# A change to a kernel

A Trainium2 kernel in raw Bass. Each change is traced through the code before it is run; then its result is given, and at the end why.

## The inputs

From the reference program:

~~~python
kernel_name = 'mk_xattn_ffn_d1_seqx_r4_959b85'
~~~

The reference program's inputs, by name, type and shape:

~~~text
x: float32 [4, 512, 256]
ctx_512: float32 [4, 1024, 128]
L0_xattn_Wk: float32 [256, 256]
L0_xattn_bk: float32 [256]
L0_xattn_Wq: float32 [256, 256]
L0_xattn_bq: float32 [256]
L0_xattn_Wv: float32 [256, 256]
L0_xattn_bv: float32 [256]
L0_xattn_Wck: float32 [128, 256]
L0_xattn_bck: float32 [256]
L0_xattn_Wcq: float32 [256, 256]
L0_xattn_bcq: float32 [256]
L0_xattn_Wcv: float32 [128, 256]
L0_xattn_bcv: float32 [256]
L0_xattn_Wp: float32 [256, 256]
L0_xattn_bp: float32 [256]
L0_ffn_router_scale: float32 [256]
L0_ffn_router_w: float32 [256, 8]
L0_ffn_gating_w: float32 [8, 2, 512, 256]
L0_ffn_linear_w: float32 [8, 512, 256]
L0_ffn_per_expert_scale: float32 [8]
~~~

## The kernel

This version passes the check below. Parts that the changes do not touch are left out, as marked.

~~~python
from contextlib import ExitStack
import numpy as np
import concourse.bass as bass
from concourse import mybir
F32 = mybir.dt.float32
BF16 = mybir.dt.bfloat16
I32 = mybir.dt.int32
ACT = mybir.ActivationFunctionType
ALU = mybir.AluOpType
AX = mybir.AxisListType
P = 128
B, T, C = 4, 512, 256
TC, CC = 1024, 128
H = 16
D = C // H
CH = C // P
QT = T // P
KS, KC = T // P, TC // P
GH = 4
NG = B * H // GH
VW = 32
E = 8
NSPLIT = 3
PAIR_ROWS = 6 * D
SHIFT_ROWS = NSPLIT
MASKED = -1.0e38
SCALE = float(D) ** -0.5
LN_EPS = 1e-5
RMS_EPS = 1e-6
def reached(eng, sem, count):
    if not (isinstance(count, int) and count <= 0):
        eng.wait_ge(sem, count)
ROOT_STEPS = 6
def root_input(dve, var, eps, root, step, done, scale=1.0):
    dve.wait_ge(step, done)
    dve.tensor_scalar(root[:, 0, :], var, scale, eps, ALU.mult, ALU.add).then_inc(step, 1)
def inverse_of_root(dve, root, out, step, done, root_ready, roots):
    dve.wait_ge(root_ready, roots)
    dve.reciprocal(out, root[:, 1, :]).then_inc(step, 1)
    dve.wait_ge(step, done + 1)
    dve.tensor_tensor(root[:, 2, :], out, out, ALU.mult).then_inc(step, 1)
    dve.wait_ge(step, done + 2)
    dve.tensor_tensor(root[:, 2, :], root[:, 2, :], root[:, 0, :], ALU.mult).then_inc(step, 1)
    dve.wait_ge(step, done + 3)
    dve.tensor_scalar(root[:, 2, :], root[:, 2, :], -0.5, 1.5, ALU.mult, ALU.add).then_inc(step, 1)
    dve.wait_ge(step, done + 4)
    dve.tensor_tensor(out, out, root[:, 2, :], ALU.mult).then_inc(step, 1)
    dve.wait_ge(step, done + 5)
def inverse_root(dve, var, eps, root, out, step, done, root_ready, roots, scale=1.0):
    root_input(dve, var, eps, root, step, done, scale)
    inverse_of_root(dve, root, out, step, done + 1, root_ready, roots)
def reached_apart(eng, sem, count, passed):
    if not (isinstance(count, int) and count <= 0):
        eng.wait_ge(sem, count)
        eng.sem_inc(passed, 1)
LAST_CTX_JOB = ("value", KS + 7)
JOBS = [("turn", 0), ("split", "kc", 0, 0), ("turn", 1), ("value", KS + 0), ("split", "kc", 1, 0), ("value", KS + 1),
        ("split", "q", 0, 0), ("value", KS + 2), ("split", "q", 1, 0), ("value", KS + 3),
        ("split", "kc", 0, 1), ("value", KS + 4), ("split", "k", 0, 0), ("value", KS + 5),
        ("split", "k", 1, 0), ("value", KS + 6), ("split", "kc", 1, 1), LAST_CTX_JOB, ("value", 0),
        ("split", "qc", 0, 0), ("value", 1), ("value", 2), ("split", "qc", 1, 0), ("value", 3)]
MEASURE_JOB, ROOT_JOB, NORM_JOB = ("value", KS + 3), ("split", "kc", 0, 1), ("value", KS + 5)
NS = sum(j[0] == "split" for j in JOBS)
NV = sum(j[0] == "value" for j in JOBS)
LN_STEPS = 2 * QT + ROOT_STEPS
S_PSUM, V_PSUM, PARTS = 5, 2, 5
V_RUN = 4
V_RUNS = NV // V_RUN
assert NS % S_PSUM == 0 and NS % PARTS == 0 and NV % V_RUN == 0 and NS % 2 == 0 and NV % V_PSUM == 0
def build_projections(nc, a, scr):
    with ExitStack() as ctx:
        def sb(name, shape, dt=F32):
            return ctx.enter_context(nc.sbuf_tensor(name, shape, dt))
        def sem(name):
            return ctx.enter_context(nc.semaphore(name))
        x_in = sb("x_in", [P, QT, C])
        ctx_in = sb("ctx_in", [P, TC])
        w_in = {n: sb(f"w_{n}", [P, CH, C]) for n in ("q", "k", "v", "qc")}
        wc_in = {n: sb(f"w_{n}", [P, C]) for n in ("kc", "vc")}
        b_col = {n: sb(f"b_{n}", [P, CH]) for n in ("q", "k", "qc", "kc")}
        b_row = {n: sb(f"b_{n}", [P, C]) for n in ("v", "vc")}
        ident = sb("ident_a", [P, P])
        stats = sb("stats_a", [P, QT, 6])
        mean_var = sb("mean_var_a", [P, QT, 2])
        rstd = sb("rstd_a", [P, QT])
        root = sb("root_a", [P, 3, QT])
        xn = sb("xn", [P, QT, C])
        xnT = sb("xnT", [P, CH, T])
        proj = sb("proj", [P, 2, T])
        rest = sb("rest", [P, 2, T])
        parts = sb("parts", [P, PARTS, NSPLIT, T], BF16)
        v_out = sb("v_out", [P, V_RUNS, H // GH, V_RUN, GH * D])
        ps_split = [ctx.enter_context(nc.psum_tensor(f"ps_split{i}", [P, T], F32)) for i in range(S_PSUM)]
        ps_value = [ctx.enter_context(nc.psum_tensor(f"ps_value{i}", [P, T], F32)) for i in range(V_PSUM)]
        ps_xT = ctx.enter_context(nc.psum_tensor("ps_xT", [P, T], F32))
        wc_loaded = sem("wc_loaded")
        w_loaded, b_loaded, x_loaded, ctx_loaded = sem("w_loaded"), sem("b_loaded"), sem("x_loaded"), sem("ctx_loaded")
        ident_ready = sem("ident_a_ready")
        ln_step, root_ready, xn_ready = sem("ln_step_a"), sem("root_a_ready"), sem("xn_ready")
        xT_ready, xT_copied = sem("xT_ready"), sem("xT_copied")
        split_mm, part1 = sem("split_mm"), sem("part1")
        rest1, part2, part3 = sem("rest1"), sem("part2"), sem("part3")
        part_stored = [sem(f"part_stored{i}") for i in range(PARTS)]
        value_mm, value_copied = sem("value_mm"), sem("value_copied")
        value_stored = [sem(f"value_stored{i}") for i in range(V_RUNS)]
        N_BIASES = 6
        dve_passed, sp_passed = sem("dve_passed_a"), sem("sp_passed_a")
        block = ctx.enter_context(nc.Block())
        @block.sync
        def _(sp):
            def load_ctx(b):
                sp.dma_start(ctx_in[:, :], a["ctxT"][b]).then_inc(ctx_loaded, 16)
            def load_x(b):
                sp.dma_start(x_in[:, :, :], a["x"][b].rearrange("(j p) c -> p j c", p=P)).then_inc(x_loaded, 16)
            load_x(0)
            load_ctx(0)
            for n, src in (("kc", "Wck"), ("vc", "Wcv")):
                sp.dma_start(wc_in[n][:, :], a[src]).then_inc(wc_loaded, 16)
            for n, src in (("q", "Wq"), ("k", "Wk"), ("v", "Wv"), ("qc", "Wcq")):
                sp.dma_start(w_in[n][:, :, :], a[src].rearrange("(c p) n -> p c n", p=P)).then_inc(w_loaded, 16)
            def body(b, last):
                if not last:
                    sp.wait_ge(xn_ready, b + 1)
                    load_x(b + 1)
                s = v = 0
                for job in JOBS:
                    if job[0] == "split":
                        _, dst, m, blk = job
                        reached_apart(sp, part3, b * NS + s + 1 + 2, sp_passed)
                        cols = slice(blk * T, (blk + 1) * T)
                        sp.dma_start(scr[dst][b, m * (P // D):(m + 1) * (P // D), :, :, cols].rearrange("h d p t -> (h d) p t"),
                                     parts[:, s % PARTS, :, :]).then_inc(part_stored[s % PARTS], 16)
                        s += 1
                    elif job[0] == "value":
                        v += 1
                        if v % V_RUN == 0:
                            reached_apart(sp, value_copied, b * NV + v + V_PSUM, sp_passed)
                            tiles = slice(job[1] + 1 - V_RUN, job[1] + 1)
                            sp.dma_start(scr["v"][b, :, :, tiles, :].rearrange("g p k f -> p g (k f)"),
                                         v_out[:, v // V_RUN - 1].rearrange("p g k f -> p g (k f)"))\
                              .then_inc(value_stored[v // V_RUN - 1], 16)
                    if job == LAST_CTX_JOB and not last:
                        sp.wait_ge(value_mm, b * NV + KC)
                        load_ctx(b + 1)
            with sp.Fori(0, B - 1) as b:
                body(b, False)
            body(B - 1, True)
            for i in range(PARTS):
                sp.wait_ge(part_stored[i], 16 * (B * (NS // PARTS) + 1))
            for i in range(V_RUNS):
                sp.wait_ge(value_stored[i], 16 * (B + 1))
        @block.gpsimd
        def _(pool):
            for q in part_stored:
                pool.sem_inc(q, 16)
            for n, src in (("q", "bq"), ("k", "bk"), ("qc", "bcq"), ("kc", "bck")):
                pool.dma_start(b_col[n][:, :], a[src]).then_inc(b_loaded, 16)
            for n, src in (("v", "bv"), ("vc", "bcv")):
                pool.dma_start(b_row[n][:, :], a[src].rearrange("(o n) -> o n", o=1).to_broadcast([P, C]))\
                    .then_inc(b_loaded, 16)
            pool.memset(ident[:, :], 0.0).then_inc(ident_ready, 1)
            pool.wait_ge(ident_ready, 1)
            pool.affine_select(out=ident[:, :], in_=ident[:, :], compare_op=ALU.not_equal, fill=1.0,
                               base=0, pattern=[[-1, P]], channel_multiplier=1).then_inc(ident_ready, 1)
        @block.scalar
        def _(act):
            act.sem_inc(part1, S_PSUM)
            act.sem_inc(xT_copied, 1)
            act.wait_ge(b_loaded, 16 * N_BIASES)
            def take_root(b):
                act.wait_ge(ln_step, b * LN_STEPS + 2 * QT + 1)
                act.activation(root[:, 1, :], root[:, 0, :], ACT.Sqrt).then_inc(root_ready, 1)
            def body(b, last):
                def second_part(s):
                    act.wait_ge(rest1, b * NS + s + 1 + 2)
                    act.activation(parts[:, s % PARTS, 1, :], rest[:, s % 2, :], ACT.Identity).then_inc(part2, 1)
                s = 0
                for job in JOBS:
                    if job[0] == "turn":
                        c = job[1]
                        act.wait_ge(xT_ready, b * CH + c + 1 + CH)
                        act.activation(xnT[:, c, :], ps_xT[:, :], ACT.Identity).then_inc(xT_copied, 1)
                    if job[0] != "split":
                        continue
                    bias = b_col[job[1]][:, job[2]:job[2] + 1]
                    act.wait_ge(split_mm, b * NS + s + 1)
                    act.wait_ge(rest1, b * NS + s + 1)
                    act.activation(proj[:, s % 2, :], ps_split[s % S_PSUM][:, :], ACT.Identity, bias=bias)
                    act.wait_ge(part_stored[s % PARTS], (b * (NS // PARTS) + s // PARTS + 1) * 16)
                    act.activation(parts[:, s % PARTS, 0, :], ps_split[s % S_PSUM][:, :], ACT.Identity, bias=bias)\
                       .then_inc(part1, 1)
                    if s:
                        second_part(s - 1)
                    if job == ROOT_JOB and not last:
                        take_root(b + 1)
                    s += 1
                second_part(NS - 1)
            take_root(0)
            with act.Fori(0, B - 1) as b:
                body(b, False)
            body(B - 1, True)
        @block.vector
        def _(dve):
            dve.sem_inc(rest1, 2)
            dve.sem_inc(part3, 2)
            dve.sem_inc(value_copied, V_PSUM)
            for q in value_stored:
                dve.sem_inc(q, 16)
            dve.wait_ge(b_loaded, 16 * N_BIASES)
            def measure(b):
                reached_apart(dve, x_loaded, (b + 1) * 16, dve_passed)
                for j in range(QT):
                    dve.bn_stats(stats[:, j, :], x_in[:, j, :]).then_inc(ln_step, 1)
                for j in range(QT):
                    reached_apart(dve, ln_step, b * LN_STEPS + j + 1, dve_passed)
                    dve.bn_aggr(mean_var[:, j, :], stats[:, j, :]).then_inc(ln_step, 1)
                root_input(dve, mean_var[:, :, 1], LN_EPS, root, ln_step, b * LN_STEPS + 2 * QT)
            def norm(b):
                inverse_of_root(dve, root, rstd[:, :], ln_step, b * LN_STEPS + 2 * QT + 1, root_ready, b + 1)
                dve.wait_ge(xT_ready, b * CH + CH)
                for j in range(QT):
                    ins = dve.tensor_scalar(xn[:, j, :], x_in[:, j, :], mean_var[:, j, 0:1], rstd[:, j:j + 1],
                                            ALU.subtract, ALU.mult)
                ins.then_inc(xn_ready, 1)
            def body(b, last):
                def third_part(s):
                    dve.wait_ge(part2, b * NS + s + 1)
                    dve.tensor_tensor(parts[:, s % PARTS, 2, :], rest[:, s % 2, :], parts[:, s % PARTS, 1, :],
                                      ALU.subtract).then_inc(part3, 1)
                s = v = 0
                for job in JOBS:
                    if job[0] == "split":
                        dve.wait_ge(part1, b * NS + s + 1 + S_PSUM)
                        dve.wait_ge(part3, b * NS + s + 1)
                        dve.tensor_tensor(rest[:, s % 2, :], proj[:, s % 2, :], parts[:, s % PARTS, 0, :],
                                          ALU.subtract).then_inc(rest1, 1)
                        if s:
                            third_part(s - 1)
                        s += 1
                    elif job[0] == "value":
                        dve.wait_ge(value_mm, b * NV + v + 1)
                        dve.wait_ge(value_stored[v // V_RUN], b * 16 + 16)
                        bias = b_row["v" if job[1] < KS else "vc"]
                        dve.tensor_tensor(v_out[:, v // V_RUN, :, v % V_RUN, :],
                                          ps_value[v % V_PSUM][:, 0:C].rearrange("p (g f) -> p g f", g=H // GH),
                                          bias[:, :].rearrange("p (g f) -> p g f", g=H // GH), ALU.add)\
                           .then_inc(value_copied, 1)
                        v += 1
                    if job == MEASURE_JOB and not last:
                        measure(b + 1)
                    if job == NORM_JOB and not last:
                        norm(b + 1)
                third_part(NS - 1)
            measure(0)
            norm(0)
            with dve.Fori(0, B - 1) as b:
                body(b, False)
            body(B - 1, True)
        @block.tensor
        def _(pe):
            pe.sem_inc(xT_ready, CH)
            pe.wait_ge(ident_ready, 2)
            pe.wait_ge(wc_loaded, 16 * len(wc_in))
            with pe.Fori(0, B) as b:
                pe.wait_ge(ctx_loaded, (b + 1) * 16)
                s = v = 0
                for job in JOBS:
                    if job[0] == "turn":
                        c = job[1]
                        if c == 0:
                            pe.wait_ge(xn_ready, b + 1)
                        pe.wait_ge(xT_copied, b * CH + c + 1)
                        for j in range(QT):
                            ins = pe.transpose(ps_xT[:, j * P:(j + 1) * P], xn[:, j, c * P:(c + 1) * P], ident[:, :])
                        ins.then_inc(xT_ready, 1)
                    if job[0] == "split":
                        _, name, m, blk = job
                        pe.wait_ge(part1, b * NS + s + 1)
                        out = ps_split[s % S_PSUM][:, :]
                        if name == "q" and m == 0:
                            pe.wait_ge(w_loaded, 16 * len(w_in))
                            pe.wait_ge(xT_copied, b * CH + CH + 1)
                        if name == "kc":
                            ins = pe.matmul(out, wc_in["kc"][:, m * P:(m + 1) * P], ctx_in[:, blk * T:(blk + 1) * T],
                                            start=True, stop=True)
                        else:
                            for c in range(CH):
                                ins = pe.matmul(out, w_in[name][:, c, m * P:(m + 1) * P], xnT[:, c, :],
                                                start=(c == 0), stop=(c == CH - 1))
                        ins.then_inc(split_mm, 1)
                        s += 1
                    elif job[0] == "value":
                        j = job[1]
                        pe.wait_ge(value_copied, b * NV + v + 1)
                        out = ps_value[v % V_PSUM][:, 0:C]
                        if j >= KS:
                            ins = pe.matmul(out, ctx_in[:, (j - KS) * P:(j - KS + 1) * P], wc_in["vc"][:, :],
                                            start=True, stop=True)
                        else:
                            for c in range(CH):
                                ins = pe.matmul(out, xnT[:, c, j * P:(j + 1) * P], w_in["v"][:, c, :],
                                                start=(c == 0), stop=(c == CH - 1))
                        ins.then_inc(value_mm, 1)
                        v += 1
STEPS = KS + KC
UNITS = 2 * GH * QT
SELF_UNITS = GH * QT
MAX_BANKS = 4
assert E == (NG - 2) // 2 + 1
PAIR_OF_ONES = float(np.uint32(0x3F803F80).view(np.float32))
ROWS = NSPLIT * GH * QT
LOAD_A = 16 * 12
LOAD_B = 16 * 13
Q_STACK = [0, 1, 2, 0, 1, 0]
K_STACK = [0, 0, 0, 1, 1, 2]
def units_of_step(k):
    if k < KS:
        return range(GH * k, GH * k + GH)
    return range(SELF_UNITS + 2 * (k - KS), SELF_UNITS + 2 * (k - KS) + 2)
def build_attention(nc, scr, y_all, experts):
    with ExitStack() as ctx:
        def sb(name, shape, dt=F32):
            return ctx.enter_context(nc.sbuf_tensor(name, shape, dt))
        def sem(name):
            return ctx.enter_context(nc.semaphore(name))
        q_self = [sb(f"q_self{i}", [P, GH, T], BF16) for i in range(2)]
        k_self = [sb(f"k_self{i}", [P, GH, T], BF16) for i in range(2)]
        q_cross = [sb(f"q_cross{i}", [P, GH, T], BF16) for i in range(2)]
        k_cross = [sb(f"k_cross{i}", [P, GH, TC], BF16) for i in range(2)]
        values_in = [sb(f"values_in{i}", [P, STEPS, GH * D]) for i in range(2)]
        values = [sb(f"values{i}", [P, STEPS, GH * VW]) for i in range(2)]
        ident = sb("ident_b", [P, P])
        ident_h = sb("ident_bh", [P, P], BF16)
        mask_q = sb("mask_q", [P, P], BF16)
        mask_k = sb("mask_k", [P, P], BF16)
# ... lines 336 to 343 left out
        ps_max = [ctx.enter_context(nc.psum_tensor(f"ps_max{i}", [P, TC], F32)) for i in range(2)]
        ps_score = [ctx.enter_context(nc.psum_tensor(f"ps_score{i}", [P, T], F32)) for i in range(2)]
        ps_sum = ctx.enter_context(nc.psum_tensor("ps_sum", [P, T], F32))
        ps_turn = ctx.enter_context(nc.psum_tensor("ps_turn", [P, T], F32))
        turn_h = ps_turn[:, :].bitcast(BF16)
        def max_bank(u):
            return ps_max[u % MAX_BANKS // 2][:, u % 2 * T:(u % 2 + 1) * T]
# ... lines 351 to 364 left out
        def groups(eng, group):
            group(0, 0, 1, False, True)
            with eng.Fori(0, (NG - 2) // 2) as i:
                group(i * 2 + 1, 1, i + 1, True, True)
                group(i * 2 + 2, 0, i + 2, True, True)
            group(NG - 1, 1, NG // 2, True, False)
        @block.sync
        def _(sp):
            def load_stack(dst, src, n, parts, loaded):
                rows = src.rearrange("b (g j) d p t -> (b g) p d j t", j=GH)
                for r, p in enumerate(parts):
                    sp.dma_start(dst[r * D:(r + 1) * D], rows[n, p]).then_inc(loaded, 16)
            def load_self(n, s):
                load_stack(q_self[s], scr["q"], n, Q_STACK, self_loaded[s])
                load_stack(k_self[s], scr["k"], n, K_STACK, self_loaded[s])
            def load_cross(n, s):
                load_stack(q_cross[s], scr["qc"], n, Q_STACK, cross_loaded[s])
                load_stack(k_cross[s], scr["kc"], n, K_STACK, cross_loaded[s])
                sp.dma_start(values_in[s][:, :, :], scr["v"].rearrange("b g p k f -> (b g) p k f")[n])\
                  .then_inc(cross_loaded[s], 16)
# ... lines 385 to 388 left out
            def load_weights(e, which):
                w, name = ((w_gate, "gating_w"), (w_down, "linear_w"))[which]
                m = w.shape[1] // E
                sp.dma_start(w[:, bass.ds(e * m, m)], a[name][:, bass.ds(e * m, m)]).then_inc(experts_loaded, 16)
            with sp.Fori(0, (NG - 2) // 2) as i:
                for s in range(2):
                    n = i * 2 + s
                    reached_apart(sp, summed, n * STEPS + KS, sp_passed)
                    load_self(n + 2, s)
                    reached_apart(sp, summed, n * STEPS + STEPS, sp_passed)
# ... lines 399 to 403 left out
        def _(pool):
# ... lines 405 to 416 left out
            def split_maxima(kind, n):
                at = (n * 2 + kind) * 3 + 4
                nm, rest, parts = neg_max[kind], neg_rest[kind], neg_parts[kind]
                reached_apart(pool, unit_max, n * UNITS + SELF_UNITS * (kind + 1), pool_passed)
                pool.tensor_copy(parts[:, 0, :], nm[:, :]).then_inc(split_step, 1)
                pool.wait_ge(split_step, at + 1)
                pool.tensor_tensor(rest[:, :], nm[:, :], parts[:, 0, :], ALU.subtract).then_inc(split_step, 1)
                reached_apart(pool, split_step, at + 2, pool_passed)
                pool.tensor_copy(parts[:, 1, :], rest[:, :]).then_inc(split_step, 1)
                pool.wait_ge(split_step, at + 3)
                pool.tensor_tensor(parts[:, 2, :], rest[:, :], parts[:, 1, :], ALU.subtract).then_inc(neg_split, 1)
            def send_rows(kind, n, slot):
                stack = (q_self, q_cross)[kind][slot]
                reached_apart(pool, rows_copied, n * 2 + kind + 1, pool_passed)
                pool.dma_start(stack[PAIR_ROWS:PAIR_ROWS + SHIFT_ROWS].rearrange("p j t -> p (j t)"),
                               shift_rows[kind][:, :]).then_inc((shift_self, shift_cross)[kind][slot], 16)
            def place_values(n, slot, k):
                reached_apart(pool, cross_loaded[slot], k * LOAD_B, pool_passed)
                reached_apart(pool, summed, n * STEPS - STEPS, pool_passed)
                pool.tensor_copy(values[slot][:, :, :].rearrange("p k (j f) -> p (k j) f", j=GH)[:, :, 1:1 + D],
                                 values_in[slot][:, :, :].rearrange("p k (j f) -> p (k j) f", j=GH))\
                    .then_inc(values_ready, 1)
            def add_cross(n):
                pool.wait_ge(scaled, n * 2 + 2)
                y = y_all[:, n, :, :]
                pool.tensor_tensor(y, y, y_cross[:, :, :, :].rearrange("p q j d -> p q (j d)"), ALU.add)\
                    .then_inc(y_added, 1)
            def group(n, slot, k, prev, nxt):
                send_rows(1, n, slot)
                if prev:
                    add_cross(n - 1)
                if nxt:
                    split_maxima(0, n + 1)
                    send_rows(0, n + 1, 1 - slot)
                    place_values(n + 1, 1 - slot, k + (slot == 1))
                    split_maxima(1, n + 1)
# ... lines 453 to 465 left out
        def _(act):
            def copy_rows(kind, n):
                act.wait_ge(rows_turned, n * 2 + kind + 1)
                act.activation(shift_rows[kind][:, :], turn_h[0:ROWS, 0:P], ACT.Copy).then_inc(rows_copied, 1)
            def copy_sums(kind, n):
                act.wait_ge(summed, n * STEPS + (STEPS if kind else KS))
                act.activation(sums[kind][:, :], ps_sum[:, :], ACT.Copy).then_inc(sums_copied, 1)
            def group(n, slot, k, prev, nxt):
                for step in range(STEPS):
                    off = step * P if step < KS else 0
                    reached(act, summed, n * STEPS + step - 1)
                    for h in range(GH):
# ... lines 478 to 481 left out
                    if step == 0:
                        copy_rows(1, n)
                        if prev:
                            copy_sums(1, n - 1)
                    if step == KS:
                        copy_sums(0, n)
                    if step == KS + 4 and nxt:
                        copy_rows(0, n + 1)
            copy_rows(0, 0)
# ... lines 491 to 493 left out
        def _(dve):
            def units(n, us):
                for u in us:
                    h, t = divmod(u % SELF_UNITS, QT)
                    kind = u // SELF_UNITS
                    scores = ps_max[u % 2][:, :] if kind else max_bank(u)[:, 0:(t + 1) * P]
                    dve.wait_ge(unit_ready, n * UNITS + u + 1)
                    dve.tensor_reduce(neg_max[kind][:, h * QT + t:h * QT + t + 1], scores,
                                      AX.X, ALU.max, negate=True).then_inc(unit_max, 1)
            def normalise(kind, n):
                t = ps_turn[:, :].rearrange("p (q j f) -> p q j f", q=QT, j=GH)
# ... lines 505 to 508 left out
                if kind:
                    reached(dve, y_added, n)
                    out = y_cross[:, :, :, :]
                else:
                    out = y_all[:, n, :, :].rearrange("p q (j d) -> p q j d", j=GH)
                dve.tensor_tensor(out, t[:, :, :, 1:1 + D], v.to_broadcast([P, QT, GH, D]), ALU.mult)\
                   .then_inc(scaled, 1)
            def group(n, slot, k, prev, nxt):
                for step in range(STEPS):
                    if nxt:
                        units(n + 1, units_of_step(step))
                    if step == 1 and prev:
                        normalise(1, n - 1)
                    if step == KS + 2:
                        normalise(0, n)
            units(0, range(SELF_UNITS))
# ... lines 525 to 530 left out
        def _(pe):
            def unit(n, u, slot):
                h, t = divmod(u % SELF_UNITS, QT)
                q = (q_self, q_cross)[u // SELF_UNITS][slot][0:PAIR_ROWS, h, t * P:(t + 1) * P]
                if u < SELF_UNITS:
                    reached(pe, unit_max, n * UNITS + (u - 3 if u >= MAX_BANKS else u // 2 - 1))
                    out = max_bank(u)
                    pe.matmul(out[:, 0:(t + 1) * P], q, k_self[slot][0:PAIR_ROWS, h, 0:(t + 1) * P],
                              start=True, stop=False)
                    pe.matmul(out[:, t * P:(t + 1) * P], ident_h[:, :], mask_q[:, :],
                              start=False, stop=True).then_inc(unit_ready, 1)
                    return
                before = u - SELF_UNITS
                reached(pe, unit_max, n * UNITS + (u - 1 if before >= 2 else SELF_UNITS - 2 + 2 * before))
                for c in range(TC // T):
                    ins = pe.matmul(ps_max[u % 2][:, c * T:(c + 1) * T], q,
                                    k_cross[slot][0:PAIR_ROWS, h, c * T:(c + 1) * T], start=True, stop=True)
                ins.then_inc(unit_ready, 1)
            def scores(n, step, h, slot):
# ... lines 550 to 552 left out
                out = ps_score[h % 2]
                if step < KS:
                    off = step * P
                    pe.matmul(out[:, off:T], k_self[slot][0:last, h, off:off + P], q_self[slot][0:last, h, off:T],
                              start=True, stop=False)
                    ins = pe.matmul(out[:, off:off + P], ident_h[:, :], mask_k[:, :], start=False, stop=True)
                else:
                    off = (step - KS) * P
                    ins = pe.matmul(out[:, :], k_cross[slot][0:last, h, off:off + P], q_cross[slot][0:last, h, :],
                                    start=True, stop=True)
                ins.then_inc(scores_ready, 1)
            def weigh(n, step, slot):
                off = step * P if step < KS else 0
                first = step in (0, KS)
                last = step in (KS - 1, STEPS - 1)
                if first:
                    reached(pe, sums_copied, n * 2 + (1 if step else 0))
                pe.wait_ge(probs_ready, (n * STEPS + step + 1) * GH)
                for h in range(GH):
                    ins = pe.matmul(ps_sum[h * VW:(h + 1) * VW, off:T], values[slot][:, step, h * VW:(h + 1) * VW],
                                    probs[step % 2][:, h, off:T], start=first, stop=last, tile_position=(0, h * VW))
                ins.then_inc(summed, 1)
            def turn_rows(kind, n):
                if kind:
                    pe.wait_ge(rows_copied, n * 2 + 1)
                else:
                    reached(pe, scaled, n * 2 - 1)
                reached_apart(pe, neg_split, n * 2 + kind + 1, pe_passed)
                pe.transpose(turn_h[0:ROWS, 0:P], neg_parts[kind][:, :, :].rearrange("p s j -> p (s j)"),
                             ident_h[:, :]).then_inc(rows_turned, 1)
            def turn_sums(kind, n):
                if kind:
                    if not (isinstance(n, int) and n == NG - 1):
                        pe.wait_ge(rows_copied, n * 2 + 4)
                    else:
                        pe.wait_ge(scaled, n * 2 + 1)
                else:
                    pe.wait_ge(rows_copied, n * 2 + 2)
                    reached(pe, scaled, n * 2)
# ... lines 592 to 595 left out
            def group(n, slot, k, prev, nxt):
                for step in range(STEPS):
# ... lines 598 to 601 left out
                    if step == 1:
                        pe.wait_ge(values_ready, n + 1)
                    if step == KS:
                        pe.wait_ge(shift_cross[slot], k * 16)
                        if nxt:
                            pe.wait_ge(cross_loaded[1 - slot], (k + (slot == 1)) * LOAD_B)
                    if not nxt:
                        fill = ((), (), (), ())
                    elif step < KS:
                        fill = tuple((u,) for u in units_of_step(step))
                    else:
                        u0, u1 = units_of_step(step)
                        fill = ((u0,), (), (u1,), ())
# ... lines 615 to 622 left out
                    if step == 0:
                        turn_rows(1, n)
                    elif step == KS + 4 and nxt:
                        turn_rows(0, n + 1)
                    if step == 1 and prev:
                        turn_sums(1, n - 1)
                    if step == KS + 2:
                        turn_sums(0, n)
            pe.wait_ge(consts, 4)
# ... lines 632 to 642 left out
TOPK = 2
HID = 512
HC = HID // P
NT = B * T // P
SLOT_TILES = NT * TOPK + E - 1
DUMP = B * T
def build_router_inputs(nc, a, y_all, x2_rows, out_rows, logits):
    with ExitStack() as ctx:
        def sb(name, shape, dt=F32):
            return ctx.enter_context(nc.sbuf_tensor(name, shape, dt))
        def sem(name):
            return ctx.enter_context(nc.semaphore(name))
# ... lines 655 to 673 left out
        ps_T = [ctx.enter_context(nc.psum_tensor(f"ps_T{i}", [P, T], F32)) for i in range(CH)]
        ps_o = [[ctx.enter_context(nc.psum_tensor(f"ps_proj{s}{i}", [P, 2, C], F32)) for i in range(QT // 2)]
                for s in range(2)]
        ps_l = ctx.enter_context(nc.psum_tensor("ps_logits", [P, NT, E], F32))
# ... lines 678 to 685 left out
        N_LOADS = 4
        ROWS_STEPS = 2 * QT
        sp_passed = sem("sp_passed_c")
        block = ctx.enter_context(nc.Block())
        def batches(eng, body):
            with eng.Fori(0, B // 2) as i:
                for s in range(2):
                    body(i * 2 + s, s, i + 1)
        @block.sync
        def _(sp):
            for b in range(B):
# ... lines 697 to 699 left out
                if b == 0:
                    sp.dma_start(wp[:, :, :], a["Wp"].rearrange("(c p) n -> p c n", p=P)).then_inc(loaded, 16)
                    sp.dma_start(wr[:, :, :], a["router_w"].rearrange("(c p) e -> p c e", p=P)).then_inc(loaded, 16)
                    sp.dma_start(router_scale[:, :], a["router_scale"]).then_inc(loaded, 16)
                    sp.dma_start(bp_row[:, :], a["bp"].rearrange("(o n) -> o n", o=1).to_broadcast([P, C]))\
                      .then_inc(loaded, 16)
            sp.wait_ge(consts, 3)
            for rows in (x2_rows, out_rows):
                sp.dma_start(rows[DUMP:DUMP + P], zero_rows[:, :]).then_inc(spare_stored, 16)
            def store_x1(b, s, k):
                reached_apart(sp, x1_ready, b + 1 + 2, sp_passed)
                sp.dma_start(out_rows[bass.ds(b * T, T)].rearrange("(j p) c -> p j c", p=P),
                             x1[:, bass.ds(b * QT, QT), :]).then_inc(x1_stored, 16)
            def store_x2(b, s, k):
                reached_apart(sp, x2_ready, b + 1, sp_passed)
                sp.dma_start(x2_rows[bass.ds(b * T, T)].rearrange("(j p) c -> p j c", p=P), x2[s][:, :, :])\
                  .then_inc(x2_stored[s], 16)
# ... lines 717 to 723 left out
        def _(pool):
# ... lines 725 to 730 left out
            def add_bias(b, s, k):
                pool.wait_ge(x_loaded[s], k * 16)
                rows = x1[:, bass.ds(b * QT, QT), :]
                pool.tensor_tensor(rows, rows, bp_row[:, :].rearrange("p (o c) -> p o c", o=1).to_broadcast([P, QT, C]),
                                   ALU.add).then_inc(x_biased, 1)
            batches(pool, add_bias)
        @block.scalar
        def _(act):
            act.sem_inc(T_copied, CH)
            def copy_turned(n, s, k):
                for c in range(CH):
                    act.wait_ge(T_ready, n * CH + c + 1 + 2 * CH)
                    act.wait_ge(products, 2 * n + 2)
                    act.activation(turned[s][:, c, :], ps_T[c][:, :], ACT.Identity).then_inc(T_copied, 1)
# ... lines 745 to 758 left out
        def _(dve):
# ... lines 760 to 767 left out
            def add_and_measure(b, s, k):
                dve.wait_ge(x_biased, b + 1)
                for i in range(QT // 2):
                    dve.wait_ge(products, 2 * b + i + 1 + 4)
                    rows = x1[:, b * QT + 2 * i:b * QT + 2 * i + 2, :]
                    ins = dve.tensor_tensor(rows, ps_o[s][i][:, :, :], rows, ALU.add)
                ins.then_inc(x1_ready, 1)
                dve.wait_ge(x1_ready, b + 1 + 2)
# ... lines 776 to 780 left out
            def norm(b, s, k):
# ... lines 782 to 789 left out
                for j in range(QT):
                    dve.wait_ge(squared, b * QT + j + 1)
                    dve.tensor_tensor_reduce(squares[:, :], x2[s][:, j, :], x2[s][:, j, :], 1.0, 0.0, ALU.mult,
                                             ALU.add, square_sum[:, b * QT + j:b * QT + j + 1]).then_inc(squared, 1)
            for b in range(B):
                add_and_measure(b, b % 2, b // 2 + 1)
# ... lines 796 to 804 left out
            dve.tensor_tensor(logits[:, :, :], ps_l[:, :, :],
                              rms_scaled[:, :].rearrange("p (i o) -> p i o", o=1).to_broadcast([P, NT, E]), ALU.mult)\
               .then_inc(logits_ready, 1)
        @block.tensor
        def _(pe):
            pe.sem_inc(T_ready, 2 * CH)
            pe.sem_inc(products, 4)
            pe.wait_ge(consts, 3)
            def turn(src, n):
                for c in range(CH):
                    pe.wait_ge(T_copied, n * CH + c + 1)
                    for j in range(QT):
                        ins = pe.transpose(ps_T[c][:, j * P:(j + 1) * P], src[:, j, c * P:(c + 1) * P], ident[:, :])
                    ins.then_inc(T_ready, 1)
            def multiply(out, n, s, weights):
                pe.wait_ge(T_copied, (n + 2) * CH)
                for j in range(QT):
                    for c in range(CH):
                        ins = pe.matmul(out(j), turned[s][:, c, j * P:(j + 1) * P], weights[:, c, :],
                                        start=(c == 0), stop=(c == CH - 1))
                    if j % 2:
                        ins.then_inc(products, 1)
            with pe.Fori(0, B // 2) as i:
                for s in range(2):
                    pe.wait_ge(y_copied, i * 2 + s + 1)
                    turn(y_in[s], i * 2 + s)
                pe.wait_ge(loaded, 16 * N_LOADS)
                for s in range(2):
# ... lines 833 to 835 left out
            with pe.Fori(0, B // 2) as i:
                for s in range(2):
                    pe.wait_ge(x2_ready, i * 2 + s + 1)
                    turn(x2[s], i * 2 + s + B)
                for s in range(2):
                    multiply(lambda j: ps_l[:, bass.ds((i * 2 + s) * QT + j, 1), :].rearrange("p o e -> p (o e)"),
                             i * 2 + s + B, s, wr_scaled)
LOWEST = -3.0e38
WHOLE = 1.5 * 2.0 ** 23
def build_routing(nc, a, logits, slot_row, slot_weight, tile_expert):
    with ExitStack() as ctx:
        def sb(name, shape, dt=F32):
            return ctx.enter_context(nc.sbuf_tensor(name, shape, dt))
        def sem(name):
            return ctx.enter_context(nc.semaphore(name))
# ... lines 851 to 866 left out
        over = sb("over", [P, E, NT])
        tiles = sb("tiles", [P, E])
        before = sb("before", [P, E, E])
        first_tile = sb("first_tile", [P, E])
# ... lines 871 to 880 left out
        earlier = sb("earlier", [P, P], BF16)
# ... lines 882 to 888 left out
        ps_place = ctx.enter_context(nc.psum_tensor("ps_place", [P, NT, E], F32))
        ps_count = ctx.enter_context(nc.psum_tensor("ps_count", [P, NT, E], F32))
        ps_slots = ctx.enter_context(nc.psum_tensor("ps_slots", [P, 2, SLOT_TILES], F32))
# ... lines 892 to 894 left out
        N_CONSTS = 11
        block = ctx.enter_context(nc.Block())
        @block.sync
        def _(sp):
            sp.dma_start(per_expert[:, :], a["per_expert_scale"].rearrange("(o n) -> o n", o=1).to_broadcast([P, E]))\
              .then_inc(loaded, 16)
        @block.gpsimd
        def _(pool):
            done = [0]
            def const(ins):
                done[0] += 1
                ins.then_inc(consts, 1)
                pool.wait_ge(consts, done[0])
# ... lines 908 to 914 left out
            for t, pattern, base, per_row in ((tile_128, [[P, NT]], 0, 0), (slot_tile, [[1, SLOT_TILES]], 0, 0),
                                              (order, [[-1, E]], E, 0), (column, [[1, P]], 0, 0),
                                              (token, [[P, NT]], 1, 1), (dump, [[0, 1]], DUMP + 1, 1)):
                const(pool.iota(t[:, :], pattern, base=base, channel_multiplier=per_row,
                                allow_small_or_imprecise_dtypes=True))
            assert done[0] == N_CONSTS
        @block.scalar
        def _(act):
            act.wait_ge(shifted_ready, 1)
            act.activation(probs[:, :, :], shifted[:, :, :], ACT.Exp).then_inc(exp_ready, 1)
        @block.vector
        def _(dve):
            done = [0]
            def link(ins):
                done[0] += 1
                ins.then_inc(step, 1)
                dve.wait_ge(step, done[0])
            def along(t, n):
                return t[:, :].rearrange("p (i o) -> p i o", o=1).to_broadcast([P, NT, n])
            def per_tile(t, n):
                return t[:, :].rearrange("p (o e) -> p o e", o=1).to_broadcast([P, NT, n])
            full = [P, NT, E]
            link(dve.tensor_reduce(top[:, :], logits[:, :, :], AX.X, ALU.max))
# ... lines 938 to 940 left out
            for k in range(TOPK):
# ... lines 942 to 944 left out
                if k == 0:
                    link(dve.scalar_tensor_tensor(others[:, :, :], chosen[0][:, :, :], LOWEST, logits[:, :, :],
                                                  ALU.mult, ALU.add))
                    link(dve.tensor_reduce(top[:, :], others[:, :, :], AX.X, ALU.max))
                    link(dve.tensor_tensor(work[:, :, :], others[:, :, :], along(top, E), ALU.is_equal))
            dve.tensor_tensor(either_h[:, :, :], chosen[0][:, :, :], chosen[1][:, :, :], ALU.add).then_inc(either_ready, 1)
            link(dve.tensor_tensor(either[:, :, :], chosen[0][:, :, :], chosen[1][:, :, :], ALU.add))
            dve.wait_ge(loaded, 16)
# ... lines 953 to 1004 left out
        def _(pe):
# ... lines 1006 to 1008 left out
            for i in range(NT - 1):
                n = NT - 1 - i
                pe.matmul(ps_place[:, i + 1:NT, :], ones_h[:, :], either_h[:, i:i + 1, :].to_broadcast([P, n, E]),
                          start=False, stop=(n == 1))
            pe.matmul(ps_count[:, :, :], ones_h[:, :], either_h[:, :, :], start=True, stop=True).then_inc(placed, 1)
            for k in range(TOPK):
                pe.wait_ge(onehot_ready, (k + 1) * 3)
# ... lines 1016 to 1019 left out
def build_experts(nc, x2_rows, out_rows, slot_row, slot_weight, tile_expert, w_gate, w_down,
                  experts_loaded):
    with ExitStack() as ctx:
        def sb(name, shape, dt=F32):
            return ctx.enter_context(nc.sbuf_tensor(name, shape, dt))
        def sem(name):
            return ctx.enter_context(nc.semaphore(name))
# ... lines 1027 to 1036 left out
        ps_gate = [[ctx.enter_context(nc.psum_tensor(f"ps_gate{i}{j}", [P, HID], F32)) for j in range(2)]
                   for i in range(2)]
        ps_xT = ctx.enter_context(nc.psum_tensor("ps_xT_e", [P, CH, P], F32))
        ps_hT = ctx.enter_context(nc.psum_tensor("ps_hT", [P, HC, P], F32))
        ps_y = [ctx.enter_context(nc.psum_tensor(f"ps_y{i}", [P, C], F32)) for i in range(2)]
# ... lines 1042 to 1050 left out
        LAST = SLOT_TILES - 1
        assert LAST % 2 == 0
        def each_tile(eng, body):
            body(0, 0, 1)
            body(1, 1, 1)
            with eng.Fori(1, LAST // 2) as i:
                body(i * 2, 0, i + 1)
                body(i * 2 + 1, 1, i + 1)
            body(LAST, 0, LAST // 2 + 1)
        @block.gpsimd
        def _(pool):
# ... lines 1062 to 1066 left out
            def gather(t, s, k):
                reached(pool, x_turned, t - 1)
                reached_apart(pool, gathered[s], k * 16 - 16, pool_passed)
                pool.tensor_copy(rows_in[:, s, :], slot_row[:, bass.ds(t, 1)]).then_inc(rows_set, 1)
                reached_apart(pool, rows_set, t + 1, pool_passed)
                pool.indirect_dma_start(x_in[s][:, :], None, x2_rows, bass.IndirectOffsetOnAxis(rows_in[:, s, :], 0))\
                    .then_inc(gathered[s], 16)
            def add_back(t, s, k):
                reached_apart(pool, added, t * 16, pool_passed)
                pool.tensor_copy(rows_out[:, s, :], slot_row[:, bass.ds(t, 1)]).then_inc(rows_back_set, 1)
                pool.wait_ge(rows_back_set, t + 1)
                reached_apart(pool, y_ready, t + 1, pool_passed)
                pool.indirect_dma_start(out_rows, bass.IndirectOffsetOnAxis(rows_out[:, s, :], 0), y_out[s][:, :], None,
                                        compute_op=ALU.add).then_inc(added, 16)
            gather(0, 0, 1)
            gather(1, 1, 1)
# ... lines 1083 to 1095 left out
        def _(act):
            def tile(t, s, k):
                act.wait_ge(x_turned, t + 1)
                reached(act, gates_ready, (t - 1) * 2)
                act.activation(xT[s][:, :, :], ps_xT[:, :, :], ACT.Copy).then_inc(x_copied, 1)
                act.wait_ge(gates_ready, t * 2 + 1)
                reached(act, hidden_ready, t - 1)
                act.activation(gelu[s][:, :], ps_gate[s][0][:, :], ACT.Gelu_apprx_tanh).then_inc(gelu_ready, 1)
            each_tile(act, tile)
# ... lines 1105 to 1122 left out
            def turn_x(t, s, k):
                pe.wait_ge(gathered[s], k * 16)
                reached(pe, x_copied, t)
                for c in range(CH):
                    ins = pe.transpose(ps_xT[:, c, :], x_in[s][:, c * P:(c + 1) * P], ident[:, :])
                ins.then_inc(x_turned, 1)
            def expert(t):
                return pe.value_load(tile_expert[0:1, bass.ds(t, 1)], min_val=0, max_val=E - 1)
            def gate(t, s, j, e):
                if j == 0:
                    pe.wait_ge(x_copied, t + 1)
                    reached(pe, hidden_ready, t - 1)
                for c in range(CH):
                    ins = pe.matmul(ps_gate[s][j][:, :], xT[s][:, c, :],
                                    w_gate[:, bass.ds(e * (CH * 2 * HID) + (c * 2 + j) * HID, HID)],
                                    start=(c == 0), stop=(c == CH - 1))
                ins.then_inc(gates_ready, 1)
            def turn_hidden(t, s, k):
                pe.wait_ge(hidden_ready, t + 1)
                reached(pe, h_copied, t)
                for c in range(HC):
                    ins = pe.transpose(ps_hT[:, c, :], hidden[s][:, c * P:(c + 1) * P], ident[:, :])
                ins.then_inc(h_turned, 1)
            def down(t, s, e):
                pe.wait_ge(h_copied, t + 1)
                reached(pe, y_ready, t - 1)
                for c in range(HC):
                    ins = pe.matmul(ps_y[s][:, :], hiddenT[s][:, c, :],
                                    w_down[:, bass.ds(e * (HC * C) + c * C, C)], start=(c == 0), stop=(c == HC - 1))
                ins.then_inc(down_ready, 1)
            def tile(t, s, k, more=2):
                e_next = expert(t + 1) if more > 0 else None
                e = expert(t)
                if more > 0:
                    gate(t + 1, 1 - s, 0, e_next)
                turn_hidden(t, s, k)
                if more > 1:
                    turn_x(t + 2, s, k + 1)
                if more > 0:
                    gate(t + 1, 1 - s, 1, e_next)
                down(t, s, e)
# ... lines 1164 to 1178 left out
def build_program(nc, a, out_rows):
    scr = {n: nc.dram_tensor(f"scr_{n}", [B, H, D, NSPLIT, TC if n == "kc" else T], BF16).ap()
           for n in ("q", "k", "qc", "kc")}
    scr["v"] = nc.dram_tensor("scr_v", [B, H // GH, P, STEPS, GH * D], F32).ap()
    x2_rows = nc.dram_tensor("x2_rows", [DUMP + P, C], F32).ap()
    with ExitStack() as ctx:
        def sb(name, shape, dt=F32):
            return ctx.enter_context(nc.sbuf_tensor(name, shape, dt))
# ... lines 1187 to 1193 left out
        experts_loaded = ctx.enter_context(nc.semaphore("experts_loaded"))
# ... lines 1195 to 1200 left out
def kernel(**inputs):
# ... lines 1202 to 1204 left out
    def columns(v):
        return v.reshape(-1, P).T
# ... lines 1207 to 1215 left out
    for name, v in laid.items():
        v = np.ascontiguousarray(v)
        arrays[f"in_{name}"] = v
        args[name] = nc.dram_tensor(f"in_{name}", v.shape, mybir.dt.from_np(v.dtype), kind="ExternalInput").ap()
    out = nc.dram_tensor("out_rows", [DUMP + P, C], F32, kind="ExternalOutput").ap()
# ... lines 1221 to 1224 left out
~~~

## The check

Each version is built for the chip and then run in the instruction-level simulator with its race detector on. The run must end, and the outputs must be finite and agree with the reference within bounds. A version can fail by a data race, a semaphore race, a deadlock, NaN or inf, wrong values, a read of memory that it has not written, or a refusal by the build. The simulator fills memory that was never written with NaN and refuses most reads of bytes that still belong to an earlier tile.

## Change 1, to the kernel above

~~~diff
--- before.py
+++ after.py
@@ -53,18 +53,19 @@
     if not (isinstance(count, int) and count <= 0):
         eng.wait_ge(sem, count)
         eng.sem_inc(passed, 1)
-LAST_CTX_JOB = ("value", KS + 7)
-JOBS = [("turn", 0), ("split", "kc", 0, 0), ("turn", 1), ("value", KS + 0), ("split", "kc", 1, 0), ("value", KS + 1),
-        ("split", "q", 0, 0), ("value", KS + 2), ("split", "q", 1, 0), ("value", KS + 3),
-        ("split", "kc", 0, 1), ("value", KS + 4), ("split", "k", 0, 0), ("value", KS + 5),
-        ("split", "k", 1, 0), ("value", KS + 6), ("split", "kc", 1, 1), LAST_CTX_JOB, ("value", 0),
-        ("split", "qc", 0, 0), ("value", 1), ("value", 2), ("split", "qc", 1, 0), ("value", 3)]
-MEASURE_JOB, ROOT_JOB, NORM_JOB = ("value", KS + 3), ("split", "kc", 0, 1), ("value", KS + 5)
+LAST_CTX_JOB = ("split", "kc", 1, 1)
+JOBS = [("turn", 0), ("split", "kc", 0, 0), ("turn", 1), ("value", KS + 0), ("split", "kc", 1, 0),
+        ("split", "q", 0, 0), ("value", KS + 2), ("split", "kc", 0, 1), ("value", KS + 4),
+        ("split", "q", 1, 0), ("value", KS + 6), LAST_CTX_JOB,
+        ("split", "k", 0, 0), ("value", 0), ("split", "k", 1, 0),
+        ("split", "qc", 0, 0), ("value", 2), ("split", "qc", 1, 0)]
+MEASURE_JOB, ROOT_JOB, NORM_JOB = ("value", KS + 6), ("split", "k", 0, 0), ("split", "k", 1, 0)
+CTX_SPLITS = sum(j[0] == "split" for j in JOBS[:JOBS.index(LAST_CTX_JOB) + 1])
 NS = sum(j[0] == "split" for j in JOBS)
 NV = sum(j[0] == "value" for j in JOBS)
 LN_STEPS = 2 * QT + ROOT_STEPS
 S_PSUM, V_PSUM, PARTS = 5, 2, 5
-V_RUN = 4
+V_RUN = 2
 V_RUNS = NV // V_RUN
 assert NS % S_PSUM == 0 and NS % PARTS == 0 and NV % V_RUN == 0 and NS % 2 == 0 and NV % V_PSUM == 0
 def build_projections(nc, a, scr):
@@ -89,9 +90,9 @@
         proj = sb("proj", [P, 2, T])
         rest = sb("rest", [P, 2, T])
         parts = sb("parts", [P, PARTS, NSPLIT, T], BF16)
-        v_out = sb("v_out", [P, V_RUNS, H // GH, V_RUN, GH * D])
+        v_out = sb("v_out", [P, V_RUNS, H // GH, 2 * V_RUN, GH * D])
         ps_split = [ctx.enter_context(nc.psum_tensor(f"ps_split{i}", [P, T], F32)) for i in range(S_PSUM)]
-        ps_value = [ctx.enter_context(nc.psum_tensor(f"ps_value{i}", [P, T], F32)) for i in range(V_PSUM)]
+        ps_value = [ctx.enter_context(nc.psum_tensor(f"ps_value{i}", [P, 2, C], F32)) for i in range(V_PSUM)]
         ps_xT = ctx.enter_context(nc.psum_tensor("ps_xT", [P, T], F32))
         wc_loaded = sem("wc_loaded")
         w_loaded, b_loaded, x_loaded, ctx_loaded = sem("w_loaded"), sem("b_loaded"), sem("x_loaded"), sem("ctx_loaded")
@@ -135,12 +136,12 @@
                         v += 1
                         if v % V_RUN == 0:
                             reached_apart(sp, value_copied, b * NV + v + V_PSUM, sp_passed)
-                            tiles = slice(job[1] + 1 - V_RUN, job[1] + 1)
+                            tiles = slice(job[1] + 2 - 2 * V_RUN, job[1] + 2)
                             sp.dma_start(scr["v"][b, :, :, tiles, :].rearrange("g p k f -> p g (k f)"),
                                          v_out[:, v // V_RUN - 1].rearrange("p g k f -> p g (k f)"))\
                               .then_inc(value_stored[v // V_RUN - 1], 16)
                     if job == LAST_CTX_JOB and not last:
-                        sp.wait_ge(value_mm, b * NV + KC)
+                        sp.wait_ge(split_mm, b * NS + CTX_SPLITS)
                         load_ctx(b + 1)
             with sp.Fori(0, B - 1) as b:
                 body(b, False)
@@ -241,9 +242,11 @@
                         dve.wait_ge(value_mm, b * NV + v + 1)
                         dve.wait_ge(value_stored[v // V_RUN], b * 16 + 16)
                         bias = b_row["v" if job[1] < KS else "vc"]
-                        dve.tensor_tensor(v_out[:, v // V_RUN, :, v % V_RUN, :],
-                                          ps_value[v % V_PSUM][:, 0:C].rearrange("p (g f) -> p g f", g=H // GH),
-                                          bias[:, :].rearrange("p (g f) -> p g f", g=H // GH), ALU.add)\
+                        at = v % V_RUN * 2
+                        dve.tensor_tensor(v_out[:, v // V_RUN, :, at:at + 2, :].rearrange("p g k f -> p k g f"),
+                                          ps_value[v % V_PSUM][:, :, :].rearrange("p k (g f) -> p k g f", g=H // GH),
+                                          bias[:, :].rearrange("p (o g f) -> p o g f", o=1, g=H // GH)
+                                          .to_broadcast([P, 2, H // GH, GH * D]), ALU.add)\
                            .then_inc(value_copied, 1)
                         v += 1
                     if job == MEASURE_JOB and not last:
@@ -290,16 +293,16 @@
                         ins.then_inc(split_mm, 1)
                         s += 1
                     elif job[0] == "value":
-                        j = job[1]
                         pe.wait_ge(value_copied, b * NV + v + 1)
-                        out = ps_value[v % V_PSUM][:, 0:C]
-                        if j >= KS:
-                            ins = pe.matmul(out, ctx_in[:, (j - KS) * P:(j - KS + 1) * P], wc_in["vc"][:, :],
-                                            start=True, stop=True)
-                        else:
-                            for c in range(CH):
-                                ins = pe.matmul(out, xnT[:, c, j * P:(j + 1) * P], w_in["v"][:, c, :],
-                                                start=(c == 0), stop=(c == CH - 1))
+                        for j in (job[1], job[1] + 1):
+                            out = ps_value[v % V_PSUM][:, j % 2, :]
+                            if j >= KS:
+                                ins = pe.matmul(out, ctx_in[:, (j - KS) * P:(j - KS + 1) * P], wc_in["vc"][:, :],
+                                                start=True, stop=True)
+                            else:
+                                for c in range(CH):
+                                    ins = pe.matmul(out, xnT[:, c, j * P:(j + 1) * P], w_in["v"][:, c, :],
+                                                    start=(c == 0), stop=(c == CH - 1))
                         ins.then_inc(value_mm, 1)
                         v += 1
 STEPS = KS + KC
~~~

### Trace

1. The hunks in order.
   - `JOBS`, `LAST_CTX_JOB`, `MEASURE_JOB`, `ROOT_JOB` and `NORM_JOB` are rewritten. Each value job now names a pair of tiles. `CTX_SPLITS` is new and `V_RUN` becomes 2.
   - `v_out` takes `2 * V_RUN` in its tile dimension, and `ps_value` becomes `[P, 2, C]`.
   - SP: the `tiles` slice of the value store changes, and `load_ctx(b + 1)` is gated by `split_mm` instead of `value_mm`.
   - DVE: one bias add covers two tiles, using 4-D views of `v_out`, `ps_value` and the bias row.
   - PE: each value job loops over two `j`, writes the halves of one bank and increments `value_mm` once.

2. Job table. Splits: kc00 s0, kc10 s1, q00 s2, kc01 s3, q10 s4, kc11 s5, k00 s6, k10 s7, qc00 s8, qc10 s9. Values: 4 is v0 (before s1), 6 is v1 (after s2), 8 is v2 (after s3), 10 is v3 (after s4), 0 is v4 (after s6), 2 is v5 (after s8). So NS=10, NV=6, V_RUNS=3, CTX_SPLITS=6. The assert's terms 10%5, 6%2, 10%2 and 6%2 are all 0. Pairs 4..11 and 0..3 cover all 12 tiles once. All four named jobs appear in the list.

3. Sizes. `v_out` was 3·4·4·64 floats and is 3·4·(2·2)·64, unchanged. `ps_value` is 2·256·4 = 2048 bytes, one bank as before. Banks total 5+2+1 = 8.

4. Does the second tile's `start=True` spoil the first tile's half? For value 0, PE runs j=0 with c=0 (start) and c=1 into half 0, then j=1 with c=0 (start) and c=1 into half 1. The Trainium skill's PSUM page states that `first_mm` clears only the bits of the bank, not the data, and harms a group only if it still has matmuls to come. Half 0's group is finished by then. For j>=KS each half has one matmul. Every job's tile is even, so `j % 2` gives 0 then 1. The halves hold valid sums.

5. `value_mm` and `value_copied`. DVE's `value_copied` seed is 2. PE waits `b * NV + v + 1`: v0 needs 1, v1 needs 2, v2 needs 3 (the copy of v0, same bank), v5 needs 6 (the copy of v3). At b=1, v0 needs 7, which is 2 plus the five copies v0..v4, and v4 was the last user of bank 0. DVE waits `b*6+v+1`, and the increment sits on the pair's last matmul. TensorE matmuls complete in program order, so both halves have landed and PE is not in that bank while DVE reads. No bank conflict.

6. Is the new DVE operand form legal? Output: `[P, k=2, g=4, f=64]`, element steps 64, 256, 1. PSUM input: steps 256, 64, 1. Bias: steps 0, 64, 1 from `"p (o g f)"` with o=1, g=4, f=64. All have three free dimensions. `normalise` already gives `dve.tensor_tensor` a `[P, QT, GH, D]` output, a strided PSUM slice and a broadcast, whose sliced input does not collapse. Only one tensor input is in PSUM, and the shapes agree. The form is one this engine takes.

7. Value placement. `at = v % V_RUN * 2`: v0 puts tiles 4,5 at 0,1 and v1 puts 6,7 at 2,3 of run 0. v2, v3 put 8..11 in run 1; v4, v5 put 0..3 in run 2. SP increments v first: v=2 with job 6 gives slice(4, 8), v=4 with job 10 gives slice(8, 12), v=6 with job 2 gives slice(0, 4). All agree. Bias choice: pairs 0 and 2 take `v`, the rest `vc`, and no pair straddles KS.

8. Store waits. SP waits `value_copied >= b*6+v+2`: for v=2, b=0 that is 4, seed 2 plus two copies; for v=6 it is 8. DVE waits `value_stored[v // 2] >= 16b+16`: seed 16 plus one store per earlier batch, so the run's slot is free. The final wait is 16·(B+1) = 80 = 16+4·16. Only one store per semaphore is outstanding, because the next one's copies wait for it.

9. Can `load_ctx(b + 1)` overwrite `ctx_in` under a reader? Readers are kc00, kc10, kc01, kc11 and values 4, 6, 8, 10. In PE order every one is at or before s5, whose last matmul brings `split_mm` to `b*10+6`. That equals `b * NS + CTX_SPLITS`. The values precede s5, and in-order matmul completion covers their reads. At b=2 the value is 26. `split_mm` is incremented only by PE, once per split, so the new SP waiter meets one ordered series. The next batch's PE waits `ctx_loaded` before reading. Race question closed.

10. `xnT` and weights. The first reader of `xnT` is q00, s2, after `w_loaded` and `xT_copied >= 2b+3`. Values 0 and 2 and all k/qc splits come later on PE. ACT's overwrite in batch b+1 waits on transposes queued behind s9 of batch b, so those reads are done.

11. LayerNorm moves. `measure(b+1)` runs on DVE after v3 and waits `x_loaded >= 16(b+2)`. SP issued that load at the head of body b, after `xn_ready >= b+1`. ACT's `take_root(b+1)` follows s6 and waits `(b+1)*14+9`, which DVE's `root_input` supplies before DVE touches s5. `norm(b+1)` follows s7 on DVE and needs `root_ready >= b+2`, given by ACT after s6, before its s7. It also needs `xT_ready >= 2(b+1)+2`, which is seed 2 plus both turns of batches 0..b. So `xn` is rewritten only after its transposes. `ln_step` per batch is still 4+4+1+5 = 14.

12. Can the new order form a cycle? SP stores s4 after `third_part(4)`, which DVE does in s5, after v3; v3 needs only PE and a previous batch's store. ACT's s5 needs store s0, and s6 needs store s1; SP has issued both before its wait on s4. SP's store of s5 needs `part3 >= 10b+8`, reached in DVE's s6. ACT's s9 needs store s4, which SP passes after DVE's s5. SP's `split_mm` wait concerns s5, already met by then. The run 0 store waits for v1 after store s2, whose `third_part(2)` DVE does in s3; DVE's v2 and v3 use run 1, so neither waits for it. Every dependency points backwards.

13. Last batch. With `last` true no `load_x`, `load_ctx`, `measure`, root or norm is run. PE's Fori runs the same six values and ten splits. `part_stored` ends at 16·(4·2+1) = 144, as awaited. The scratch `v` tiles 0..11 are all written before the next stage reads them; the body of `build_program` is partly left out, but the set of tiles stored is unchanged.

14. Forecast. No fault was found. The riskiest new access is the `ctx_in` reload behind a split count; it is closed by `sp.wait_ge(split_mm, b * NS + CTX_SPLITS)` with s5 the last `ctx_in` reader in PE order. Next is the shared bank of two value tiles, closed by sequential groups and `ins.then_inc(value_mm, 1)` after the second. The version is expected to pass; a small doubt remains over how the builder takes the permuted 4-D output.

Verdict before the run: it passes the check (chance of passing: 92 in 100).

### Result

The version passed the check.

## Why change 1 passed

A near version failed with a data race:

~~~text
PsumBankConflict: PSUM bank conflict (core 0): DVE READ(ps_value0) and the earlier PE WRITE(ps_value0) both use PSUM bank 5, partitions 0-31, and nothing orders them: the earlier instruction is PE instruction #12 and engine DVE is only synchronized with PE instructions through #10.
Prior Instruction I-860 :  PE Matmult wait:S[value_copied]>=R[PE_tmp_857] out=[dt.float32@ps_value0_set+256:[[512, 128], [1, 256]]] in=[dt.float32@w_vc_set:[[256, 128], [1, 256]], dt.float32@ctx_in_set+128:[[1024, 128], [1, 128]]] start_tensor_calc=True stop_tensor_calc=True tile_size=(128, 128) tile_position=(0, 0)  update:S[value_mm]++1
[cut]
~~~

From that version to this one (the hunks that bear on the fault; one other is left out):

~~~diff
--- before.py
+++ after.py
@@ -54,16 +54,17 @@
         eng.wait_ge(sem, count)
         eng.sem_inc(passed, 1)
-LAST_CTX_JOB = ("value", KS + 7)
-JOBS = [("turn", 0), ("split", "kc", 0, 0), ("turn", 1), ("value", KS + 0), ("split", "kc", 1, 0), ("value", KS + 1),
-        ("split", "q", 0, 0), ("value", KS + 2), ("value", KS + 3), ("split", "kc", 0, 1), ("value", KS + 4),
-        ("value", KS + 5), ("split", "q", 1, 0), ("value", KS + 6), ("split", "kc", 1, 1), LAST_CTX_JOB,
-        ("split", "k", 0, 0), ("value", 0), ("split", "k", 1, 0), ("value", 1),
-        ("split", "qc", 0, 0), ("value", 2), ("split", "qc", 1, 0), ("value", 3)]
-MEASURE_JOB, ROOT_JOB, NORM_JOB = ("value", KS + 5), ("split", "kc", 1, 1), ("value", 0)
+LAST_CTX_JOB = ("split", "kc", 1, 1)
+JOBS = [("turn", 0), ("split", "kc", 0, 0), ("turn", 1), ("value", KS + 0), ("split", "kc", 1, 0),
+        ("split", "q", 0, 0), ("value", KS + 2), ("split", "kc", 0, 1), ("value", KS + 4),
+        ("split", "q", 1, 0), ("value", KS + 6), LAST_CTX_JOB,
+        ("split", "k", 0, 0), ("value", 0), ("split", "k", 1, 0),
+        ("split", "qc", 0, 0), ("value", 2), ("split", "qc", 1, 0)]
+MEASURE_JOB, ROOT_JOB, NORM_JOB = ("value", KS + 6), ("split", "k", 0, 0), ("split", "k", 1, 0)
+CTX_SPLITS = sum(j[0] == "split" for j in JOBS[:JOBS.index(LAST_CTX_JOB) + 1])
 NS = sum(j[0] == "split" for j in JOBS)
 NV = sum(j[0] == "value" for j in JOBS)
 LN_STEPS = 2 * QT + ROOT_STEPS
-S_PSUM, V_PSUM, PARTS = 5, 4, 5
-V_RUN = 4
+S_PSUM, V_PSUM, PARTS = 5, 2, 5
+V_RUN = 2
 V_RUNS = NV // V_RUN
 assert NS % S_PSUM == 0 and NS % PARTS == 0 and NV % V_RUN == 0 and NS % 2 == 0 and NV % V_PSUM == 0
@@ -90,7 +91,7 @@
         rest = sb("rest", [P, 2, T])
         parts = sb("parts", [P, PARTS, NSPLIT, T], BF16)
-        v_out = sb("v_out", [P, V_RUNS, H // GH, V_RUN, GH * D])
+        v_out = sb("v_out", [P, V_RUNS, H // GH, 2 * V_RUN, GH * D])
         ps_split = [ctx.enter_context(nc.psum_tensor(f"ps_split{i}", [P, T], F32)) for i in range(S_PSUM)]
-        ps_value = [ctx.enter_context(nc.psum_tensor(f"ps_value{i}", [P, 2, C], F32)) for i in range(V_PSUM // 2)]
+        ps_value = [ctx.enter_context(nc.psum_tensor(f"ps_value{i}", [P, 2, C], F32)) for i in range(V_PSUM)]
         ps_xT = ctx.enter_context(nc.psum_tensor("ps_xT", [P, T], F32))
         wc_loaded = sem("wc_loaded")
@@ -242,7 +243,9 @@
                         dve.wait_ge(value_stored[v // V_RUN], b * 16 + 16)
                         bias = b_row["v" if job[1] < KS else "vc"]
-                        dve.tensor_tensor(v_out[:, v // V_RUN, :, v % V_RUN, :],
-                                          ps_value[v % V_PSUM // 2][:, v % 2].rearrange("p (g f) -> p g f", g=H // GH),
-                                          bias[:, :].rearrange("p (g f) -> p g f", g=H // GH), ALU.add)\
+                        at = v % V_RUN * 2
+                        dve.tensor_tensor(v_out[:, v // V_RUN, :, at:at + 2, :].rearrange("p g k f -> p k g f"),
+                                          ps_value[v % V_PSUM][:, :, :].rearrange("p k (g f) -> p k g f", g=H // GH),
+                                          bias[:, :].rearrange("p (o g f) -> p o g f", o=1, g=H // GH)
+                                          .to_broadcast([P, 2, H // GH, GH * D]), ALU.add)\
                            .then_inc(value_copied, 1)
                         v += 1
@@ -291,14 +294,14 @@
                         s += 1
                     elif job[0] == "value":
-                        j = job[1]
                         pe.wait_ge(value_copied, b * NV + v + 1)
-                        out = ps_value[v % V_PSUM // 2][:, v % 2]
-                        if j >= KS:
-                            ins = pe.matmul(out, ctx_in[:, (j - KS) * P:(j - KS + 1) * P], wc_in["vc"][:, :],
-                                            start=True, stop=True)
-                        else:
-                            for c in range(CH):
-                                ins = pe.matmul(out, xnT[:, c, j * P:(j + 1) * P], w_in["v"][:, c, :],
-                                                start=(c == 0), stop=(c == CH - 1))
+                        for j in (job[1], job[1] + 1):
+                            out = ps_value[v % V_PSUM][:, j % 2, :]
+                            if j >= KS:
+                                ins = pe.matmul(out, ctx_in[:, (j - KS) * P:(j - KS + 1) * P], wc_in["vc"][:, :],
+                                                start=True, stop=True)
+                            else:
+                                for c in range(CH):
+                                    ins = pe.matmul(out, xnT[:, c, j * P:(j + 1) * P], w_in["v"][:, c, :],
+                                                    start=(c == 0), stop=(c == CH - 1))
                         ins.then_inc(value_mm, 1)
                         v += 1
~~~

The easiest break was two value tiles sharing one PSUM bank. The near version put tile pairs in one bank but handed them over singly: `ps_value[v % V_PSUM // 2][:, v % 2]` with `V_PSUM` 4 and `value_mm` raised per tile. The message shows PE writing `ps_value0_set+256` with `ctx_in_set+128`, which is v1, tile 5, while DVE reads `ps_value0`. That read is likely v0's bias add: its `value_mm` wait was met by v0 alone, and v1's `value_copied` wait was met by the seed.

The passing version makes the bank the unit. PE runs `for j in (job[1], job[1] + 1)` and increments `value_mm` once, after the second tile. One DVE add then reads both halves of `ps_value[v % V_PSUM]`. PE returns only after `pe.wait_ge(value_copied, b * NV + v + 1)`: v2 needs 3, seed 2 plus v0's copy. So PE and DVE never hold one bank unordered.

The deciding rule is in the message (same bank and partitions, nothing orders them) and in the Trainium skill's PSUM page, which guards by bank and quadrant, not address. That page makes the near version's overlap an error on the chip too; not run. The `start=True` of the second tile is harmless because the first tile's group has already ended.

The trace in hindsight. The forecast was right. Step 5 decided it: one increment per pair, and waits of 1, 2, 3, 6 and 7 that recount correctly. Step 4 closes the shared-bank accumulation.

Step 6 is false in "whose sliced input does not collapse". In `normalise`, q steps 4·32 = 128 and j steps 32 with count 4, so q and j merge, leaving two free dimensions. It is weaker support than claimed for the new output, whose steps 64, 256, 1 do not merge.

The pass settles the doubt over the permuted output for the build and simulator, as well as the moved LayerNorm jobs and the `split_mm` gate there. A chip run is not run. Step 13 touches left-out lines of `build_program`, but rests on the unchanged set of stored tiles.

To carry over. When two tiles are packed into one PSUM bank over the same partitions, check that the waits on the ready and free semaphores cover the whole bank, so that neither half is read while PE may write the other.
